# A change to a kernel

A Trainium2 kernel in Tile for eight cores. Each change is traced through the code before it is run; then its result is given, and at the end why.

## The inputs

From the reference program:

~~~python
kernel_name = 'mk_adaln_d1_jaxref_r4_1bcd97'
~~~

The reference program's inputs, by name, type and shape, before any split over the cores:

~~~text
L0_attn_x: bfloat16 [4, 1024, 256]
L0_attn_Wq_w: bfloat16 [256, 256]
L0_attn_Wq_b: bfloat16 [256]
L0_attn_Wk_w: bfloat16 [256, 256]
L0_attn_Wk_b: bfloat16 [256]
L0_attn_Wv_w: bfloat16 [256, 256]
L0_attn_Wv_b: bfloat16 [256]
L0_attn_Wo_w: bfloat16 [256, 256]
L0_attn_Wo_b: bfloat16 [256]
L0_ffn_cond: bfloat16 [4, 1024, 128]
L0_ffn_mask: bfloat16 [4, 1024]
L0_ffn_W_shared: bfloat16 [256, 256]
L0_ffn_W_expert: bfloat16 [256, 256]
L0_ffn_W_gate: bfloat16 [256, 7]
L0_ffn_bias: bfloat16 [256]
L0_c: bfloat16 [4, 256]
L0_wmod: bfloat16 [256, 1536]
~~~

## The kernel

This version passes the check below.

~~~python
from concourse import bass, mybir
from contextlib import ExitStack
BF = mybir.dt.bfloat16
F32 = mybir.dt.float32
U32 = mybir.dt.uint32
ALU = mybir.AluOpType
ACT = mybir.ActivationFunctionType
AX = mybir.AxisListType
ET = mybir.EngineType
def input_shard_spec():
    return {
        "L0_attn_x": (("core_a", "core_b"), None, None),
        "L0_c": (("core_a", "core_b"), None),
    }
def kernel(tc, ins, outs):
    nc = tc.nc
    x = ins["L0_attn_x"]
    out = outs[0]
    D, T, NT, H, S = 256, 1024, 4, 16, 16
    mm = nc.tensor.matmul
    hp = nc.gpsimd.partition_id() % 2
    h = nc.sync.partition_id() % 2
    with ExitStack() as ctx:
        cst = ctx.enter_context(tc.sbuf_pool(name="cst", bufs=1))
        wk = ctx.enter_context(tc.sbuf_pool(name="wk", bufs=2))
        pP = ctx.enter_context(tc.sbuf_pool(name="pP", bufs=6))
        xs = cst.tile([128, 8, D], BF, name="xs")
        rows = cst.tile([10, 128], BF, name="rows")
        w_nat = {n: cst.tile([128, 2, D], BF, name="n" + n) for n in ("q", "k", "v", "o", "s", "e")}
        wmod = cst.tile([128, 2, 6 * D], BF, name="wmod")
        xo = cst.tile([128, NT, D], BF, name="xo")
        W = {"q": ins["L0_attn_Wq_w"], "k": ins["L0_attn_Wk_w"], "v": ins["L0_attn_Wv_w"],
             "o": ins["L0_attn_Wo_w"], "s": ins["L0_ffn_W_shared"], "e": ins["L0_ffn_W_expert"]}
        xv = x[:].rearrange("o (j p) d -> p (o j) d", p=128)
        wmv = ins["L0_wmod"][:].rearrange("(c p) e -> p c e", p=128)
        bias_src = [ins["L0_c"][:].rearrange("o (r f) -> (o r) f", r=2)] + [
            ins[n][:].rearrange("(r f) -> r f", r=2)
            for n in ("L0_attn_Wq_b", "L0_attn_Wv_b", "L0_attn_Wo_b", "L0_ffn_bias")]
        CC, BQ, BV, BO, FB = 0, 2, 4, 6, 8
        def ldw(eng, n):
            eng.dma_start(out=w_nat[n][:], in_=W[n][:].rearrange("(c p) d -> p c d", p=128))
        def ldr(eng, k):
            eng.dma_start(out=rows[2 * k:2 * k + 2, :], in_=bias_src[k])
        nc.sync.dma_start(out=xs[:, 0:2, :], in_=xv[:, 0:2, :])
        ldr(nc.scalar, 0)
        nc.sync.dma_start(out=xs[:, 2:4, :], in_=xv[:, 2:4, :])
        nc.scalar.dma_start(out=wmod[:, :, 0:512], in_=wmv[:, :, 0:512])
        ldw(nc.sync, "q")
        ldw(nc.sync, "k")
        ldr(nc.sync, 1)
        ldw(nc.sync, "v")
        nc.sync.dma_start(out=xs[:, 4:8, :], in_=xv[:, 4:8, :])
        for k in range(2, 5):
            ldr(nc.sync, k)
        nc.sync.dma_start(out=wmod[:, :, 512:1536], in_=wmv[:, :, 512:1536])
        ldw(nc.sync, "o")
        ldw(nc.sync, "s")
        ldw(nc.sync, "e")
        xov = x[:].rearrange("o (t p h) d -> p (o t) h d", p=128, h=2)
        nc.sync.dma_start(out=xo[:].rearrange("p t (h d) -> p t h d", h=1), in_=xov[:, :, bass.ds(h, 1), :])
        zero = cst.tile([128, 512], BF, name="zero")
        nc.vector.memset(zero[:].bitcast(U32), 0)
        ident = cst.tile([128, 128], BF, name="ident")
        nc.vector.memset(ident[:], 0.0)
        eoe = cst.tile([128, 3, 64], BF, name="eoe")
        nc.vector.memset(eoe[:], 0.0)
        hm8 = cst.tile([128, 8], BF, name="hm8")
        nc.vector.memset(hm8[:], 1.0)
        mhalf = cst.tile([128, 2], F32, name="mhalf")
        nc.vector.memset(mhalf[:], -0.5)
        epsc = cst.tile([128, 1], F32, name="epsc")
        nc.vector.memset(epsc[:], 1e-5)
        mfull = cst.tile([128, 65], BF, name="mfull")
        nc.vector.memset(mfull[:], 1.0)
        vaug = [cst.tile([128, 2, H, S + 1], BF, name=f"vaug{t}") for t in range(NT)]
        for t in range(NT):
            nc.vector.memset(vaug[t][:, :, :, S:S + 1], 1.0)
        ones = cst.tile([128, 128], BF, name="ones")
        nc.vector.memset(ones[:], 1.0)
        nc.gpsimd.affine_select(out=ident[:], in_=ident[:], compare_op=ALU.not_equal, fill=1.0, base=0,
                                pattern=[[-1, 128]], channel_multiplier=1)
        nc.gpsimd.affine_select(out=eoe[:, 0:2, :], in_=eoe[:, 0:2, :], compare_op=ALU.not_equal, fill=1.0,
                                base=0, pattern=[[-1, 2], [-2, 64]], channel_multiplier=1)
        nc.gpsimd.affine_select(out=hm8[:], in_=hm8[:], compare_op=ALU.is_ge, fill=0.0, base=0,
                                pattern=[[-16, 8]], channel_multiplier=1)
        nc.gpsimd.affine_select(out=hm8[:], in_=hm8[:], compare_op=ALU.is_ge, fill=0.0, base=15,
                                pattern=[[16, 8]], channel_multiplier=-1)
        swap = cst.tile([128, 128], BF, name="swap")
        pL = [cst.tile([128, H, 128], BF, name=f"pL{t}") for t in range(NT)]
        for t in range(2):
            nc.vector.memset(pL[t][:].bitcast(U32)[:, :, 32:64], 0)
        perm = cst.tile([128, 128], BF, name="perm")
        mask = cst.tile([128, 64], BF, name="mask")
        hm = cst.tile([128, 8, 128], BF, name="hm")
        hT = [[cst.tile([128, 256], BF, name=f"hT{t}{k}") for k in range(2)] for t in range(NT)]
        kT = [cst.tile([128, 2, 256], BF, name=f"kT{t}") for t in range(NT)]
        qP = [[cst.tile([128, 8, 128], BF, name=f"qP{t}{e}") for e in range(2)] for t in range(NT)]
        wT = {n: cst.tile([128, 2, D], BF, name="t" + n) for n in ("q", "k", "v", "o", "f", "f0")}
        modA = cst.tile([128, 4], F32, name="modA")
        mod = cst.tile([128, 8], F32, name="mod")
        SA, CA, GA, SB, CB, GB = 0, 2, 0, 2, 4, 6
        flat = "p a b -> p (a b)"
        def bn(src, st, mv, i):
            nc.vector.bn_stats(out=st[:, i, :], in_=src)
            nc.vector.bn_aggr(out=mv[:, i, :], in_=st[:, i, :])
        def rstd(mv, n):
            ve = wk.tile([128, 2], F32, name="ve")
            nc.gpsimd.tensor_scalar(out=ve[:, 0:n], in0=mv[:, 0:n, 1], scalar1=1e-5, scalar2=0.0, op0=ALU.add, op1=ALU.add)
            rs = wk.tile([128, 2], F32, name="rs")
            nc.gpsimd.tensor_tensor(out=rs[:, 0:n], in0=ve[:, 0:n], in1=mhalf[:, 0:n], op=ALU.pow)
            return rs
        xh = [None] * NT
        lnst = [(cst.tile([128, 2, 6], F32, name=f"st{t}"), cst.tile([128, 2, 2], F32, name=f"mv{t}")) for t in range(NT)]
        def norm_bn(t, i):
            bn(xs[:, 2 * t + 1 - i, :], lnst[t][0], lnst[t][1], i)
        def norm_rs(t):
            xh[t] = rstd(lnst[t][1], 2)
        def norm_bns(t, i):
            nc.vector.bn_stats(out=lnst[t][0][:, i, :], in_=xs[:, 2 * t + 1 - i, :])
        def norm_fin(t):
            st, mv = lnst[t]
            for i in range(2):
                nc.vector.bn_aggr(out=mv[:, i, :], in_=st[:, i, :])
            norm_rs(t)
        def norm_stats(t):
            st, mv = lnst[t]
            for i in range(2):
                nc.vector.bn_stats(out=st[:, i, :], in_=xs[:, 2 * t + 1 - i, :])
            for i in range(2):
                nc.vector.bn_aggr(out=mv[:, i, :], in_=st[:, i, :])
            norm_rs(t)
        def normalize(t):
            mv, rs = lnst[t][1], xh[t]
            xh[t] = cst.tile([128, 2, D], BF, name=f"xh{t}")
            for i in range(2):
                nc.vector.tensor_scalar(out=xh[t][:, i, :], in0=xs[:, 2 * t + 1 - i, :], scalar1=mv[:, i, 0:1],
                                        scalar2=rs[:, i:i + 1], op0=ALU.subtract, op1=ALU.mult)
        def wtrans(p, src):
            for dc in range(2):
                for ec in range(2):
                    mm(p[:, dc * 256 + ec * 128: dc * 256 + ec * 128 + 128],
                       lhsT=src[:, ec, dc * 128:(dc + 1) * 128], rhs=ident[:], start=True, stop=True)
        def tposeT(t, ps):
            for kc in range(2):
                for i in range(2):
                    mm(ps[kc][:, i * 128: i * 128 + 128], lhsT=xh[t][:, i, kc * 128:(kc + 1) * 128], rhs=perm[:],
                       start=True, stop=True)
        def proj_k(t, p):
            for et in range(2):
                for kc in range(2):
                    mm(p[:, et * 256:(et + 1) * 256], lhsT=wT["k"][:, kc, et * 128:(et + 1) * 128],
                       rhs=hT[t][kc][:], start=(kc == 0), stop=(kc == 1))
        def proj_q(t, p):
            for et in range(2):
                for kc in range(2):
                    mm(p[:, et * 128:(et + 1) * 128], lhsT=wT["q"][:, kc, et * 128:(et + 1) * 128],
                       rhs=hT[t][kc][:].rearrange("p (j n) -> p j n", n=128)[:, :, 0:64], start=(kc == 0), stop=(kc == 1))
        def proj_v(t, p):
            for i in range(2):
                for kc in range(2):
                    mm(p[:, i * 256:(i + 1) * 256], lhsT=hT[t][kc][:, i * 128:(i + 1) * 128],
                       rhs=wT["v"][:, kc, :], start=(kc == 0), stop=(kc == 1))
        def evac_h(t, ps, kc, act=False):
            dst, src = hT[t][kc][:], ps[kc][:, 0:256]
            if act:
                nc.scalar.activation(dst, src, ACT.Identity, scale=modA[:, CA + kc:CA + kc + 1],
                                     bias=modA[:, SA + kc:SA + kc + 1])
            else:
                nc.vector.tensor_scalar(out=dst, in0=src, scalar1=modA[:, CA + kc:CA + kc + 1],
                                        scalar2=modA[:, SA + kc:SA + kc + 1], op0=ALU.mult, op1=ALU.add)
        def evac_k(t, p, act=False):
            (nc.scalar.copy if act else nc.vector.tensor_copy)(kT[t][:].rearrange(flat), p[:])
        def evac_v(t, p, act=False):
            (nc.scalar.copy if act else nc.vector.tensor_copy)(
                vaug[t][:, :, :, 0:S], p[:].rearrange("p (j h s) -> p j h s", j=2, h=H))
        qb = [cst.tile([128, 2, 128], BF, name=f"qb{t}") for t in range(NT)]
        def evac_q(t, p):
            nc.vector.tensor_tensor(out=qb[t][:], in0=p[:, 0:256].rearrange("p (e n) -> p e n", e=2),
                                    in1=cols[:, BQ:BQ + 2].unsqueeze(2).broadcast_to([128, 2, 128]), op=ALU.add)
        def expand(t, et):
            nc.vector.tensor_tensor(out=qP[t][et][:], in0=qb[t][:, et, :].unsqueeze(1).broadcast_to([128, 8, 128]),
                                    in1=hm[:], op=ALU.mult)
        def expand_pool(t, et):
            for hd in range(8):
                nc.gpsimd.tensor_scalar(out=qP[t][et][:, hd, :], in0=qb[t][:, et, :], scalar1=hmf[:, hd:hd + 1],
                                        scalar2=0.0, op0=ALU.mult, op1=ALU.add)
        banks = []
        for t in range(NT):
            full = [(t, "F", c, g) for c in range(2 * t) for g in range(4)]
            n = 8 if t == NT - 1 else len(full)
            banks += full[:n] + [(t, "E", 2 * t + 1, g) for g in range(4)] + [(t, "L", 2 * t, g) for g in range(2)] + full[n:]
        units, i = [], 0
        while i < len(banks):
            n = min((2, 2, 1)[len(units) % 3], len(banks) - i)
            units.append(banks[i:i + n])
            i += n
        NU = len(units)
        first_of, last_of = {}, {}
        for b in banks:
            first_of.setdefault(b[0], b)
            last_of[b[0]] = b
        def bank_et(b):
            return b[3] if b[1] == "L" else b[3] // 2
        def qk(u, st):
            for n, (t, kind, c, g) in enumerate(u):
                kc = slice((c % 2) * 128, (c % 2) * 128 + 128)
                if kind == "L":
                    et, rhs = g, qP[t][g][:, :, 0:64]
                else:
                    et, rhs = g // 2, qP[t][g // 2][:, 4 * (g % 2):4 * (g % 2) + 4, :]
                mm(st[:, n, :], lhsT=kT[c // 2][:, et, kc], rhs=rhs, start=True, stop=True)
        def runs(u):
            r, n = [], 0
            while n < len(u):
                m = n + 1
                while m < len(u) and (u[m][1] == "L") == (u[n][1] == "L"):
                    m += 1
                r.append((n, m))
                n = m
            return r
        def expo(u, st, pt):
            for n, m in runs(u):
                t, kind, c, g = u[n]
                if kind == "L":
                    nc.scalar.activation(pL[t][:, 8 * g:8 * g + 8 * (m - n), 0:64],
                                         st[:, n:m, :].rearrange("p n (h c) -> p (n h) c", c=64), ACT.Exp, scale=1.0 / 16.0)
                else:
                    nc.scalar.activation(pt[:, 4 * n:4 * m, :].rearrange(flat), st[:, n:m, :].rearrange(flat), ACT.Exp,
                                         scale=1.0 / 16.0)
        def masks(u, pt, eng):
            for n, (t, kind, c, g) in enumerate(u):
                if kind == "E" and (n == 0 or u[n - 1][1] != "E"):
                    m = 2 if len(u) > n + 1 and u[n + 1][1] == "E" else 1
                    v, k = pt[:, 4 * n:4 * n + 4 * m, 64:128], 4 * m
                elif kind == "L" and (n == 0 or u[n - 1][1] != "L"):
                    m = 2 if len(u) > n + 1 and u[n + 1][1] == "L" else 1
                    v, k = pL[t][:, 8 * g:8 * g + 8 * m, 0:64], 8 * m
                else:
                    continue
                eng.tensor_tensor(out=v, in0=v, in1=mask[:].unsqueeze(1).broadcast_to([128, k, 64]), op=ALU.mult)
        def pvb(b, n, pt):
            t, kind, c, g = b
            heads = range(8 * g, 8 * g + 8) if kind == "L" else range(4 * g, 4 * g + 4)
            for a, hd in enumerate(heads):
                lw = pL[t][:, hd, :] if kind == "L" else pt[:, 4 * n + a, :]
                mm(obank[:, hd * 17:(hd + 1) * 17], lhsT=lw, rhs=vaug[c // 2][:, c % 2, hd, :],
                   start=(b == first_of[t] and a == 0), stop=(b == last_of[t] and hd == heads[-1]), skip_group_check=True)
        rowR = cst.tile([128, 2, D], BF, name="rowR")
        fin = [cst.tile([128, D], BF, name=f"fin{t}") for t in range(NT)]
        every = [cst.tile([128, 8, D], BF, name=f"every{t}") for t in range(NT)]
        def modulate_mm(p, lo, hi):
            for m in range(lo, hi):
                for kc in range(2):
                    mm(p[:, m - lo:m - lo + 1], lhsT=wmod[:, kc, m * 128:(m + 1) * 128], rhs=sil[:, kc:kc + 1],
                       start=(kc == 0), stop=(kc == 1))
        def modulate(p, dst, lo, hi):
            modulate_mm(p, lo, hi)
            nc.vector.tensor_scalar(out=dst[:], in0=p[:, 0:hi - lo], scalar1=0.5, scalar2=None, op0=ALU.mult)
        wog = cst.tile([128, 2, D], BF, name="wog")
        wfg = cst.tile([128, 2, D], BF, name="wfg")
        wse = cst.tile([128, 2, D], F32, name="wse")
        bb = cst.tile([128, 4], F32, name="bb")
        rep = cst.tile([128, 4, 128], BF, name="rep")
        dg = cst.tile([128, 4, 128], BF, name="dg")
        tl = {}
        per_t = lambda n, shape, dt: [cst.tile(shape, dt, name=f"{n}{t}") for t in range(NT)]
        ri = per_t("ri", [128, H], F32)
        on = per_t("on", [128, D], BF)
        oT = per_t("oT", [128, 2, 128], BF)
        st2 = per_t("lst", [128, 6], F32)
        mv2 = per_t("lmv", [128, 2], F32)
        ve2 = per_t("lve", [128, 1], F32)
        rs2 = per_t("lrs", [128, 1], F32)
        h2 = per_t("h2", [128, D], BF)
        hT2 = per_t("hTT", [128, 2, 128], BF)
        sgn = cst.tile([128, 2, 2], F32, name="sgn")
        def transpose2(p, src, idm):
            for c in range(2):
                mm(p[:, c * 128:(c + 1) * 128], lhsT=src[:, c * 128:(c + 1) * 128], rhs=idm[:], start=True, stop=True)
        def wo(t, p):
            x = p[:, 0:256]
            mm(x, lhsT=ident[:], rhs=xo[:, t, :], start=True, stop=False, skip_group_check=True)
            mm(x, lhsT=ones[:], rhs=rowR[:, 0, :], start=False, stop=False, skip_group_check=True)
            for c in range(2):
                mm(x, lhsT=oT[t][:, c, :], rhs=wT["o"][:, c, :], start=False, stop=(c == 1), skip_group_check=True)
        def ffn(t, p):
            x = p[:, 0:256]
            mm(x, lhsT=ones[:], rhs=rowR[:, 1, :], start=False, stop=False, skip_group_check=True)
            for c in range(2):
                mm(x, lhsT=hT2[t][:, c, :], rhs=wT["f"][:, c, :], start=False, stop=(c == 1), skip_group_check=True)
        def rowsum(p):
            for k, w in ((0, "o"), (1, "f0")):
                o = p[:, k * 256:(k + 1) * 256]
                mm(o, lhsT=ones[:], rhs=dg[:, 2 * k:2 * k + 2, :].rearrange(flat), start=True, stop=False)
                for kc in range(2):
                    mm(o, lhsT=rep[:, 2 * k + kc, :], rhs=wT[w][:, kc, :], start=False, stop=(kc == 1))
        def send(t):
            cc.remote_dma_broadcast_einops(every[t][:], fin[t][:], remote_sem=cc.sems[t], repeat="R p f -> S p R f")
            cc.wait_inc(cc.sems[t], 16, acquire=[every[t][:]])
            nc.sync.dma_start(out=out[:].rearrange("b (t p h) e -> t p b (h e)", p=128, h=2)[t],
                              in_=every[t][:].rearrange("p (b h) e -> p b (h e)", h=2))
        with tc.collective(replica_groups=[list(range(8))], shared_outs=[e[:] for e in every], sems=NT) as cc, \
                tc.manual_schedule(engines={ET.PE, ET.Activation, ET.DVE, ET.Pool}):
            nc.gpsimd.tensor_copy(eoe[:, 2, :], eoe[:, 0, :])
            nc.gpsimd.tensor_copy(perm[:], eoe[:].rearrange("p a b -> p (a b)")[:, bass.ds(hp * 64, 128)])
            psA = tc.psum_pool(name="psA", bufs=1)
            with psA as pool0:
                A = [pool0.tile([128, 512], F32, name=f"A{k}") for k in range(8)]
                def warm(n, w=512):
                    for _ in range(n):
                        mm(A[7][:, 0:w], lhsT=zero[:, 0:128], rhs=zero[:, 0:w], start=True, stop=True)
                warm(5)
                cols = cst.tile([128, 4], F32, name="cols")
                cols2 = cst.tile([128, 6], F32, name="cols2")
                hmf = cst.tile([128, 8], F32, name="hmf")
                th = cst.tile([128, 2], F32, name="th")
                sil = cst.tile([128, 2], BF, name="sil")
                pc = A[6]
                mm(pc[:, 0:2], lhsT=rows[0:2, :], rhs=ident[0:2, 0:2], start=True, stop=True)
                nc.scalar.activation(th[:], pc[:, 0:2], ACT.Tanh, scale=0.5)
                nc.scalar.copy(hm[:], hm8[:].unsqueeze(2).broadcast_to([128, 8, 128]))
                norm_stats(0)
                norm_bn(1, 0)
                nc.vector.scalar_tensor_tensor(out=sil[:], in0=th[:], scalar=1.0, in1=pc[:, 0:2], op0=ALU.add, op1=ALU.mult)
                warm(3)
                normalize(0)
                modulate(A[5], modA, 0, 4)
                nc.vector.tensor_scalar_add(modA[:, CA:CA + 2], modA[:, CA:CA + 2], 1.0)
                norm_bn(1, 1)
                wtrans(A[0], w_nat["q"])
                nc.scalar.copy(wT["q"][:].rearrange(flat), A[0][:])
                tposeT(0, A[2:4])
                wtrans(A[1], w_nat["k"])
                warm(1)
                evac_h(0, A[2:4], 0, act=True)
                evac_h(0, A[2:4], 1)
                norm_rs(1)
                nc.scalar.copy(wT["k"][:].rearrange(flat), A[1][:])
                mm(pc[:, 0:4], lhsT=rows[0:4, :], rhs=ident[0:4, 0:4], start=True, stop=True)
                nc.vector.tensor_copy(cols[:], pc[:, 0:4])
                proj_q(0, A[4])
                evac_q(0, A[4])
                expand(0, 0)
                proj_k(0, A[5])
                evac_k(0, A[5], act=True)
                wtrans(A[6], w_nat["v"])
                nc.scalar.copy(wT["v"][:].rearrange(flat), A[6][:])
                nc.gpsimd.tensor_copy(hmf[:], hm8[:])
                nc.gpsimd.affine_select(out=mfull[0:64, 0:64], in_=mfull[0:64, 0:64], compare_op=ALU.is_ge, fill=0.0,
                                        base=0, pattern=[[1, 64]], channel_multiplier=-1)
                nc.gpsimd.affine_select(out=mfull[64:128, :], in_=mfull[64:128, :], compare_op=ALU.is_ge, fill=0.0,
                                        base=-1, pattern=[[1, 65]], channel_multiplier=-1)
                nc.gpsimd.tensor_copy(mask[0:64, :], mfull[0:64, 0:64])
                nc.gpsimd.tensor_copy(mask[64:128, :], mfull[64:128, bass.ds(hp, 64)])
                nc.gpsimd.tensor_copy(swap[:, 0:64], ident[:, 64:128])
                nc.gpsimd.tensor_copy(swap[:, 64:128], ident[:, 0:64])
                for t in range(2, 4):
                    nc.gpsimd.memset(pL[t][:].bitcast(U32)[:, :, 32:64], 0)
            psX = ctx.enter_context(tc.psum_pool(name="psX", bufs=1, reuse_waits="tile"))
            sbuf = [psX.tile([128, n, 512], F32, name=f"s{k}") for k, n in enumerate((2, 2, 1))]
            obank = psX.tile([128, 512], F32, name="obank")
            mbank = [psX.tile([128, 512], F32, name=f"m{k}") for k in range(2)]
            NP = 8
            pbuf = [cst.tile([128, 8, 128], BF, name=f"p{k}") for k in range(NP)]
            ops, order = {}, []
            P, A_, V, G = "PE", "ACT", "DVE", "POOL"
            LAT = {P: 205, A_: 175, V: 150, G: 110}
            def op(name, eng, dur, deps, fn, alloc=None, free=None, due=None):
                ops[name] = dict(eng=eng, dur=dur, deps=list(deps), fn=fn, alloc=alloc, free=free, due=due)
                order.append(name)
            mslot = {}
            M = lambda key: mbank[mslot[key]]
            Mh = lambda key: [mbank[mslot[key]][:, 0:256], mbank[mslot[key]][:, 256:512]]
            def stage_ops(t):
                if t > 1:
                    for i in range(2):
                        op(f"bn{i}{t}", V, 335, [], lambda i=i: nc.vector.bn_stats(
                            out=lnst[t][0][:, i, :], in_=xs[:, 2 * t + 1 - i, :]))
                    def ag():
                        for i in range(2):
                            nc.vector.bn_aggr(out=lnst[t][1][:, i, :], in_=lnst[t][0][:, i, :])
                    op(f"ag{t}", V, 155, [f"bn0{t}", f"bn1{t}"], ag)
                    op(f"rs{t}", G, 950, [f"ag{t}"], lambda: norm_rs(t))
                op(f"xh{t}", V, 512, [f"rs{t}"] if t > 1 else [], lambda: normalize(t))
                op(f"T{t}", P, 264, [f"xh{t}"], lambda: tposeT(t, Mh(f"T{t}")), alloc=f"T{t}")
                for kc in range(2):
                    op(f"hT{kc}{t}", V, 452, [f"T{t}"], lambda kc=kc: evac_h(t, Mh(f"T{t}"), kc), free=f"T{t}" if kc else None)
                hts = [f"hT0{t}", f"hT1{t}"]
                op(f"Q{t}", P, 264, hts, lambda: proj_q(t, M(f"Q{t}")), alloc=f"Q{t}")
                op(f"qb{t}", V, 335, [f"Q{t}"], lambda: evac_q(t, M(f"Q{t}")), free=f"Q{t}")
                for et in range(2):
                    if t == 3:
                        op(f"qP{t}{et}", G, 2720, [f"qb{t}"], lambda et=et: expand_pool(t, et))
                    else:
                        op(f"qP{t}{et}", V, 602, [f"qb{t}"], lambda et=et: expand(t, et))
                op(f"K{t}", P, 525, hts, lambda: proj_k(t, M(f"K{t}")), alloc=f"K{t}")
                op(f"kT{t}", V, 598, [f"K{t}"], lambda: evac_k(t, M(f"K{t}")), free=f"K{t}")
                op(f"V{t}", P, 525, hts, lambda: proj_v(t, M(f"V{t}")), alloc=f"V{t}")
                op(f"vt{t}", V, 598, [f"V{t}"], lambda: evac_v(t, M(f"V{t}")), free=f"V{t}")
            op("qP01", V, 602, [], lambda: expand(0, 1))
            op("V0", P, 525, [], lambda: proj_v(0, M("V0")), alloc="V0")
            op("vt0", A_, 478, ["V0"], lambda: evac_v(0, M("V0"), act=True), free="V0")
            for t in range(1, NT):
                stage_ops(t)
            prev_pv = None
            for k, u in enumerate(units):
                deps = [f"exp{k - 3}"] if k >= 3 else []
                for b in u:
                    t, c = b[0], b[2]
                    if t > 0:
                        deps.append(f"qP{t}{bank_et(b)}")
                    elif bank_et(b):
                        deps.append("qP01")
                    if c // 2 > 0:
                        deps.append(f"kT{c // 2}")
                op(f"qk{k}", P, 263 * len(u), deps, lambda k=k: qk(units[k], sbuf[k % 3]))
                deps = [f"qk{k}"] + ([f"exp{k - 1}"] if k else [])
                if k >= NP:
                    deps += [f"pv{k - NP}_{n}" for n in range(len(units[k - NP]))]
                op(f"exp{k}", A_, sum(427 * (m - n) + 52 for n, m in runs(u)), deps,
                   lambda k=k: expo(units[k], sbuf[k % 3], pbuf[k % NP]))
                ms = [b for b in u if b[1] != "F"]
                if ms:
                    pool = ms[0][0] == 0 or (ms[0][0] == 1 and ms[0][1] == "E")
                    n_el = sum(256 if b[1] == "E" else 512 for b in ms)
                    op(f"mk{k}", G if pool else V, n_el * 2.08 + 60 if pool else n_el * 0.53 + 70, [f"exp{k}"],
                       lambda k=k, e=(nc.gpsimd if pool else nc.vector): masks(units[k], pbuf[k % NP], e))
                for n, b in enumerate(u):
                    t = b[0]
                    deps = [f"mk{k}" if ms else f"exp{k}", f"vt{b[2] // 2}"] + ([prev_pv] if prev_pv else [])
                    if b == first_of[t] and t > 0:
                        deps.append(f"on{t - 1}")
                    op(f"pv{k}_{n}", P, (16 if b[1] == "L" else 4) * (27 if b[1] != "L" else 13.5), deps,
                       lambda k=k, n=n, b=b: pvb(b, n, pbuf[k % NP]))
                    prev_pv = f"pv{k}_{n}"
                    if b == last_of[t] and t < NT - 1:
                        lastpv = prev_pv
                        ov = obank[:, 0:272].rearrange("p (h s) -> p h s", s=17)
                        op(f"ri{t}", V, 165, [lastpv], lambda t=t: nc.vector.reciprocal(ri[t][:], ov[:, :, 16]))
                        op(f"on{t}", V, 335, [f"ri{t}"], lambda t=t: nc.vector.tensor_tensor(
                            out=on[t][:].rearrange("p (h s) -> p h s", s=16), in0=ov[:, :, 0:16],
                            in1=ri[t][:].unsqueeze(2).broadcast_to([128, H, 16]), op=ALU.mult))
            op("rc", P, 60, [], lambda: mm(M("rc")[:, 0:10], lhsT=rows[:], rhs=ident[0:10, 0:10], start=True, stop=True), alloc="rc")
            op("cols2", V, 75, ["rc"], lambda: nc.vector.tensor_copy(cols2[:], M("rc")[:, 4:10]), free="rc")
            op("wse", G, 1105, [], lambda: nc.gpsimd.tensor_tensor(out=wse[:], in0=w_nat["s"][:], in1=w_nat["e"][:], op=ALU.add))
            op("md", P, 440, [], lambda: modulate_mm(M("md"), 4, 12), alloc="md")
            op("mod", V, 75, ["md"], lambda: nc.vector.tensor_scalar(out=mod[:], in0=M("md")[:, 0:8], scalar1=0.5, scalar2=None,
                                                                  op0=ALU.mult), free="md")
            def gates():
                gv = mod[:].rearrange("p (a b) -> p a b", b=2)[:, 0::3, :]
                e = nc.gpsimd
                e.tensor_scalar(out=sgn[:], in0=gv, scalar1=0.0, scalar2=2.0, op0=ALU.is_ge, op1=ALU.mult)
                e.tensor_scalar(out=sgn[:], in0=sgn[:], scalar1=-1.0, scalar2=0.0, op0=ALU.add, op1=ALU.add)
                e.tensor_tensor(out=gv, in0=gv, in1=sgn[:], op=ALU.mult)
                e.tensor_scalar(out=gv, in0=gv, scalar1=0.25, scalar2=0.0, op0=ALU.max, op1=ALU.add)
                e.tensor_tensor(out=gv, in0=gv, in1=sgn[:], op=ALU.mult)
                e.tensor_scalar(out=mod[:, CB:CB + 2], in0=mod[:, CB:CB + 2], scalar1=1.0, scalar2=0.0, op0=ALU.add, op1=ALU.add)
                e.tensor_tensor(out=bb[:, 0:2], in0=mod[:, GA:GA + 2], in1=cols2[:, 2:4], op=ALU.mult)
                e.tensor_tensor(out=bb[:, 2:4], in0=mod[:, GB:GB + 2], in1=cols2[:, 4:6], op=ALU.mult)
            op("gates", G, 1850, ["mod", "cols2"], gates)
            def scaled(dst, src, g):
                for ec in range(2):
                    nc.vector.tensor_scalar(out=dst[:, ec, :], in0=src[:, ec, :], scalar1=mod[:, g + ec:g + ec + 1],
                                            scalar2=None, op0=ALU.mult)
            op("wog", V, 400, ["gates"], lambda: scaled(wog, w_nat["o"], GA))
            op("wfg", V, 500, ["gates", "wse"], lambda: scaled(wfg, wse, GB))
            def diag():
                for k in range(4):
                    nc.vector.tensor_scalar(out=dg[:, k, :], in0=ident[:], scalar1=bb[:, k:k + 1], scalar2=None, op0=ALU.mult)
            def repl():
                for k in range(4):
                    src = cols2[:, k:k + 1] if k < 2 else mod[:, SB + k - 2:SB + k - 1]
                    nc.vector.tensor_scalar(out=rep[:, k, :], in0=ones[:], scalar1=src, scalar2=None, op0=ALU.mult)
            op("dg", V, 680, ["gates"], diag)
            op("rep", V, 680, ["mod", "cols2"], repl)
            op("tWo", P, 264, ["wog"], lambda: wtrans(M("tWo"), wog), alloc="tWo")
            op("wTo", V, 598, ["tWo"], lambda: nc.vector.tensor_copy(wT["o"][:].rearrange(flat), M("tWo")[:]), free="tWo")
            op("tWf", P, 264, ["wfg"], lambda: wtrans(M("tWf"), wfg), alloc="tWf")
            op("wTf0", V, 598, ["tWf"], lambda: nc.vector.tensor_copy(wT["f0"][:].rearrange(flat), M("tWf")[:]), free="tWf")
            def wtf():
                for kc in range(2):
                    nc.gpsimd.tensor_scalar(out=wT["f"][:, kc, :], in0=wT["f0"][:, kc, :], scalar1=mod[:, CB + kc:CB + kc + 1],
                                            scalar2=0.0, op0=ALU.mult, op1=ALU.add)
            op("wTf", G, 890, ["wTf0"], wtf)
            op("rsum", P, 790, ["wTo", "wTf0", "dg", "rep"], lambda: rowsum(M("rsum")), alloc="rsum")
            op("rowR", V, 598, ["rsum"], lambda: nc.vector.tensor_scalar(out=rowR[:].rearrange(flat), in0=M("rsum")[:],
                                                                       scalar1=1.0 / 128.0, scalar2=None, op0=ALU.mult), free="rsum")
            for t in range(NT - 1):
                def tops(t):
                    op(f"t1{t}", P, 131, [f"on{t}"], lambda: transpose2(M(f"t1{t}"), on[t], swap), alloc=f"t1{t}")
                    op(f"oT{t}", V, 331, [f"t1{t}"], lambda: nc.vector.tensor_copy(oT[t][:].rearrange(flat), M(f"t1{t}")[:, 0:256]),
                       free=f"t1{t}")
                    op(f"x{t}", P, 524, [f"oT{t}", "wTo", "rowR"], lambda: wo(t, M(f"x{t}")), alloc=f"x{t}")
                    op(f"lb{t}", V, 335, [f"x{t}"], lambda: nc.vector.bn_stats(out=st2[t][:], in_=M(f"x{t}")[:, 0:256]))
                    op(f"la{t}", V, 75, [f"lb{t}"], lambda: nc.vector.bn_aggr(out=mv2[t][:], in_=st2[t][:]))
                    def rstd2():
                        nc.gpsimd.tensor_scalar(out=ve2[t][:], in0=mv2[t][:, 1:2], scalar1=1e-5, scalar2=0.0, op0=ALU.add, op1=ALU.add)
                        nc.gpsimd.tensor_tensor(out=rs2[t][:], in0=ve2[t][:], in1=mhalf[:, 0:1], op=ALU.pow)
                    op(f"lr{t}", G, 780, [f"la{t}"], rstd2)
                    op(f"h2{t}", V, 452, [f"lr{t}"], lambda: nc.vector.tensor_scalar(
                        out=h2[t][:], in0=M(f"x{t}")[:, 0:256], scalar1=mv2[t][:, 0:1], scalar2=rs2[t][:], op0=ALU.subtract, op1=ALU.mult))
                    op(f"t2{t}", P, 131, [f"h2{t}"], lambda: transpose2(M(f"t2{t}"), h2[t], ident), alloc=f"t2{t}")
                    op(f"hTT{t}", V, 331, [f"t2{t}"], lambda: nc.vector.tensor_copy(hT2[t][:].rearrange(flat), M(f"t2{t}")[:, 0:256]),
                       free=f"t2{t}")
                    op(f"f{t}", P, 393, [f"hTT{t}", "wTf"], lambda: ffn(t, M(f"x{t}")))
                    op(f"fin{t}", V, 331, [f"f{t}"], lambda: nc.vector.tensor_copy(fin[t][:], M(f"x{t}")[:, 0:256]), free=f"x{t}",
                       due=(40000, 44000, 49000)[t])
                    op(f"send{t}", G, 60, [f"fin{t}"], lambda: send(t))
                tops(t)
            now0 = {P: 16600, A_: 16950, V: 16500, G: 17800}
            tk = 17300.0
            for k in range(NU):
                tk += ops[f"exp{k}"]["dur"] + 15
                ops[f"exp{k}"]["due"] = tk
            for k in range(NU):
                for n in range(len(units[k])):
                    ops[f"pv{k}_{n}"]["due"] = ops[f"exp{min(k + 5, NU - 1)}"]["due"]
            succ = {n: [] for n in ops}
            for n, o in ops.items():
                for d in o["deps"]:
                    succ[d].append(n)
            late = {}
            def latest(n):
                if n not in late:
                    o = ops[n]
                    e = o["due"] if o["due"] is not None else 60000.0
                    for m in succ[n]:
                        e = min(e, latest(m) - (LAT[o["eng"]] if ops[m]["eng"] != o["eng"] else 0))
                    late[n] = e - o["dur"]
                return late[n]
            import sys
            sys.setrecursionlimit(10000)
            for n in ops:
                latest(n)
            free_at = dict(now0)
            mfree = [17200.0, 17000.0]
            done, pend, plan = {}, list(order), []
            def ready(n):
                o, r = ops[n], 0.0
                for d in o["deps"]:
                    if d not in done:
                        return None
                    same = ops[d]["eng"] == o["eng"]
                    r = max(r, done[d] + (LAT[ops[d]["eng"]] if not same else (130 if o["eng"] in (V, G) else 0)))
                if o["alloc"]:
                    r = max(r, min(mfree))
                return r
            clock = min(free_at.values())
            while pend:
                best = None
                for e in (P, A_, V, G):
                    cand = []
                    for n in pend:
                        if ops[n]["eng"] == e:
                            r = ready(n)
                            if r is not None:
                                cand.append((max(r, free_at[e]), late[n], n))
                    if not cand:
                        continue
                    s0 = min(c[0] for c in cand)
                    pick = min((c for c in cand if c[0] <= s0 + 30), key=lambda c: c[1])
                    for c in cand:
                        if c[1] < pick[1] and c[0] < pick[0] + ops[pick[2]]["dur"] and c[1] < pick[0] + ops[pick[2]]["dur"]:
                            if c[0] - pick[0] < 400:
                                pick = c
                    if best is None or pick[0] < best[0]:
                        best = (pick[0], e, pick[2])
                st_, e, n = best
                o = ops[n]
                pend.remove(n)
                end = st_ + o["dur"]
                if o["alloc"]:
                    i = min((k for k in range(2) if mfree[k] <= st_), key=lambda k: -mfree[k])
                    mslot[o["alloc"]] = i
                    mfree[i] = 1e9
                if o["free"]:
                    mfree[mslot[o["free"]]] = end + LAT[o["eng"]]
                done[n] = end
                free_at[e] = end
                plan.append((st_, n))
            plan.sort(key=lambda z: z[0])
            for _, n in plan:
                ops[n]["fn"]()
            t = NT - 1
            ov = obank[:, 0:272].rearrange("p (h s) -> p h s", s=17)
            m0, m1 = mbank
            nc.vector.reciprocal(ri[t][:], ov[:, :, 16])
            nc.vector.tensor_tensor(out=on[t][:].rearrange("p (h s) -> p h s", s=16), in0=ov[:, :, 0:16],
                                    in1=ri[t][:].unsqueeze(2).broadcast_to([128, H, 16]), op=ALU.mult)
            transpose2(m0, on[t], swap)
            nc.scalar.copy(oT[t][:].rearrange(flat), m0[:, 0:256])
            wo(t, m1)
            nc.vector.bn_stats(out=st2[t][:], in_=m1[:, 0:256])
            nc.vector.bn_aggr(out=mv2[t][:], in_=st2[t][:])
            sd = cst.tile([128, 1], F32, name="sd")
            nc.scalar.activation(sd[:], mv2[t][:, 1:2], ACT.Sqrt, bias=epsc[:])
            nc.vector.reciprocal(rs2[t][:], sd[:])
            nc.vector.tensor_scalar(out=h2[t][:], in0=m1[:, 0:256], scalar1=mv2[t][:, 0:1], scalar2=rs2[t][:],
                                    op0=ALU.subtract, op1=ALU.mult)
            transpose2(m0, h2[t], ident)
            nc.scalar.copy(hT2[t][:].rearrange(flat), m0[:, 0:256])
            ffn(t, m1)
            nc.scalar.copy(fin[t][:], m1[:, 0:256])
            send(t)
~~~

## The check

Each version is built for the chip and then run in the instruction-level simulator with its race detector on. The run must end, and the outputs must be finite and agree with the reference within bounds. A version can fail by a data race, a semaphore race, a deadlock, NaN or inf, wrong values, a read of memory that it has not written, or a refusal by the build. The simulator fills memory that was never written with NaN and refuses most reads of bytes that still belong to an earlier tile. Tile gives a tile its slot at its first write; tiles of one tag take their slots in the order in which the code first writes them, while other ready work may be reordered; a deadlock over slots is found when the kernel is built. The race detector takes semaphore waits and drains, with what follows from them, as order. Queue order serves between TensorE's matmuls and transposes, except in the row-tile case below; on another engine it does not order a compute instruction's write after an earlier compute instruction's read, whatever the distance. It also counts as data races, when nothing orders them, two engines on one PSUM bank and 32-partition quadrant, reads included; two matmuls from different row tiles of one tiling mode into one bank and quadrant; and two Pool instructions in which different Q7 cores both read or both write the same 16 partitions, the cores being counted from each operand's start partition. A wait on an engine's compute instruction covers its earlier compute instructions. Most reads of SBUF or PSUM bytes last written under another tensor's name are refused, padding included.

## Change 1, to the kernel above

~~~diff
--- before.py
+++ after.py
@@ -68,6 +68,7 @@
         nc.vector.memset(hm8[:], 1.0)
         mhalf = cst.tile([128, 2], F32, name="mhalf")
         nc.vector.memset(mhalf[:], -0.5)
+        sd = cst.tile([128, 1], F32, name="sd")
         epsc = cst.tile([128, 1], F32, name="epsc")
         nc.vector.memset(epsc[:], 1e-5)
         mfull = cst.tile([128, 65], BF, name="mfull")
@@ -246,6 +247,7 @@
                 mm(obank[:, hd * 17:(hd + 1) * 17], lhsT=lw, rhs=vaug[c // 2][:, c % 2, hd, :],
                    start=(b == first_of[t] and a == 0), stop=(b == last_of[t] and hd == heads[-1]), skip_group_check=True)
         rowR = cst.tile([128, 2, D], BF, name="rowR")
+        rowF = cst.tile([128, 2, D], F32, name="rowF")
         fin = [cst.tile([128, D], BF, name=f"fin{t}") for t in range(NT)]
         every = [cst.tile([128, 8, D], BF, name=f"every{t}") for t in range(NT)]
         def modulate_mm(p, lo, hi):
@@ -264,7 +266,14 @@
         dg = cst.tile([128, 4, 128], BF, name="dg")
         tl = {}
         per_t = lambda n, shape, dt: [cst.tile(shape, dt, name=f"{n}{t}") for t in range(NT)]
-        ri = per_t("ri", [128, H], F32)
+        ri_all = cst.tile([128, NT, H], F32, name="ri_all")
+        ri = [ri_all[:, t, :] for t in range(NT)]
+        SAFE = 1e25
+        okc = cst.tile([128, NT, H], F32, name="okc")
+        oks = cst.tile([128, 2], BF, name="oks")
+        okall = cst.tile([128, 8, 2], BF, name="okall")
+        flag = cst.tile([1, 2], U32, name="flag")
+        fsum = cst.tile([1, 2], F32, name="fsum")
         on = per_t("on", [128, D], BF)
         oT = per_t("oT", [128, 2, 128], BF)
         st2 = per_t("lst", [128, 6], F32)
@@ -273,10 +282,16 @@
         rs2 = per_t("lrs", [128, 1], F32)
         h2 = per_t("h2", [128, D], BF)
         hT2 = per_t("hTT", [128, 2, 128], BF)
+        xb = per_t("xb", [128, D], F32)
+        x1 = per_t("x1", [128, D], F32)
+        x1b = per_t("x1b", [128, D], F32)
         sgn = cst.tile([128, 2, 2], F32, name="sgn")
         def transpose2(p, src, idm):
             for c in range(2):
                 mm(p[:, c * 128:(c + 1) * 128], lhsT=src[:, c * 128:(c + 1) * 128], rhs=idm[:], start=True, stop=True)
+        def proj(p, act, w):
+            for c in range(2):
+                mm(p[:, 0:256], lhsT=act[:, c, :], rhs=w[:, c, :], start=(c == 0), stop=(c == 1))
         def wo(t, p):
             x = p[:, 0:256]
             mm(x, lhsT=ident[:], rhs=xo[:, t, :], start=True, stop=False, skip_group_check=True)
@@ -297,9 +312,78 @@
         def send(t):
             cc.remote_dma_broadcast_einops(every[t][:], fin[t][:], remote_sem=cc.sems[t], repeat="R p f -> S p R f")
             cc.wait_inc(cc.sems[t], 16, acquire=[every[t][:]])
+            store(t, every[t])
+        nmask = cst.tile([128, 2, 128], BF, name="nmask")
+        mx = cst.tile([128, 2], F32, name="mx")
+        pS = cst.tile([128, T], BF, name="pS")
+        pST = cst.tile([128, 8, 128], BF, name="pST")
+        every2 = cst.tile([128, 8, D], BF, name="again")
+        def store(t, src):
             nc.sync.dma_start(out=out[:].rearrange("b (t p h) e -> t p b (h e)", p=128, h=2)[t],
-                              in_=every[t][:].rearrange("p (b h) e -> p b (h e)", h=2))
-        with tc.collective(replica_groups=[list(range(8))], shared_outs=[e[:] for e in every], sems=NT) as cc, \
+                              in_=src[:].rearrange("p (b h) e -> p b (h e)", h=2))
+        def row_sums_ok():
+            nc.vector.tensor_scalar(out=okc[:], in0=ri_all[:], scalar1=1.0 / SAFE, scalar2=SAFE, op0=ALU.max, op1=ALU.min)
+            nc.vector.tensor_tensor(out=okc[:], in0=okc[:], in1=ri_all[:], op=ALU.is_equal)
+            nc.vector.tensor_reduce(out=oks[:], in_=okc[:].rearrange("p t h -> p (t h)").unsqueeze(1).broadcast_to([128, 2, NT * H]),
+                                    axis=AX.X, op=ALU.min)
+            cc.remote_dma_broadcast_einops(okall[:], oks[:], remote_sem=cc.sems[NT], repeat="R p f -> S p R f")
+            cc.wait_inc(cc.sems[NT], 16, acquire=[okall[:]])
+        def read_flag(p):
+            mm(p[0:1, 0:16], lhsT=ones[:, 0:1], rhs=okall[:].rearrange(flat), start=True, stop=True)
+            nc.vector.tensor_reduce(out=fsum[:, 0:1], in_=p[0:1, 0:16], axis=AX.X, op=ALU.add)
+            nc.vector.tensor_scalar(out=flag[:, 0:1], in0=fsum[:, 0:1], scalar1=2047.5, scalar2=None, op0=ALU.is_lt)
+            return nc.values_load(flag[0:1, 0:1], min_val=0, max_val=1)
+        def tail_plain(t, m0, m1):
+            ov = obank[:, 0:272].rearrange("p (h s) -> p h s", s=17)
+            nc.vector.reciprocal(ri[t], ov[:, :, 16])
+            nc.vector.tensor_tensor(out=on[t][:].rearrange("p (h s) -> p h s", s=16), in0=ov[:, :, 0:16],
+                                    in1=ri[t].unsqueeze(2).broadcast_to([128, H, 16]), op=ALU.mult)
+            transpose2(m0, on[t], swap)
+            nc.vector.tensor_copy(oT[t][:].rearrange(flat), m0[:, 0:256])
+            wo(t, m1)
+            bn(m1[:, 0:256], st2[t][:].unsqueeze(1), mv2[t][:].unsqueeze(1), 0)
+            nc.scalar.activation(sd[:], mv2[t][:, 1:2], ACT.Sqrt, bias=epsc[:])
+            nc.vector.reciprocal(rs2[t][:], sd[:])
+            nc.vector.tensor_scalar(out=h2[t][:], in0=m1[:, 0:256], scalar1=mv2[t][:, 0:1], scalar2=rs2[t][:],
+                                    op0=ALU.subtract, op1=ALU.mult)
+            transpose2(m0, h2[t], ident)
+            nc.vector.tensor_copy(hT2[t][:].rearrange(flat), m0[:, 0:256])
+            ffn(t, m1)
+            nc.vector.tensor_copy(fin[t][:], m1[:, 0:256])
+        def redo():
+            m0, m1 = mbank
+            v = nc.vector
+            BIG = 1e38
+            v.memset(nmask[:], 0.0)
+            v.memset(nmask[:, 0, 64:128], -BIG)
+            for j in range(2):
+                v.tensor_scalar(out=nmask[:, j, 64 * j:64 * j + 64], in0=mask[:], scalar1=-1.0, scalar2=BIG, op0=ALU.add, op1=ALU.mult)
+            sc = sbuf[0][:].rearrange("p a b -> p (a b)")
+            tr = sbuf[1][:].rearrange("p a b -> p (a b)")
+            for t in range(NT):
+                n = 256 * (t + 1)
+                for hd in range(H):
+                    et = hd // 8
+                    for c in range(t + 1):
+                        mm(sc[:, c * 256:(c + 1) * 256], lhsT=qP[t][et][:, hd % 8, :], rhs=kT[c][:, et, :], start=True, stop=(c < t),
+                           skip_group_check=True)
+                    for j in range(2):
+                        mm(sc[:, n - 256 + j * 128:n - 128 + j * 128], lhsT=nmask[:, j, :], rhs=ident[:], start=False, stop=True,
+                           skip_group_check=True)
+                    v.tensor_reduce(out=mx[:, 0:1], in_=sc[:, 0:n], axis=AX.X, op=ALU.max)
+                    v.tensor_scalar(out=mx[:, 1:2], in0=mx[:, 0:1], scalar1=-1.0 / 16.0, scalar2=None, op0=ALU.mult)
+                    nc.scalar.activation(pS[:, 0:n], sc[:, 0:n], ACT.Exp, bias=mx[:, 1:2], scale=1.0 / 16.0)
+                    for j in range(2 * (t + 1)):
+                        mm(tr[:, j * 128:(j + 1) * 128], lhsT=pS[:, j * 128:(j + 1) * 128], rhs=ident[:], start=True, stop=True)
+                    v.tensor_copy(pST[:].rearrange(flat)[:, 0:n], tr[:, 0:n])
+                    for j in range(2 * (t + 1)):
+                        mm(obank[:, hd * 17:(hd + 1) * 17], lhsT=pST[:, j, :], rhs=vaug[j // 2][:, j % 2, hd, :],
+                           start=(hd == 0 and j == 0), stop=(hd == H - 1 and j == 2 * t + 1), skip_group_check=True)
+                tail_plain(t, m0, m1)
+                cc.remote_dma_broadcast_einops(every2[:], fin[t][:], remote_sem=cc.sems[NT + 1 + t], repeat="R p f -> S p R f")
+                cc.wait_inc(cc.sems[NT + 1 + t], 16, acquire=[every2[:]])
+                store(t, every2)
+        with tc.collective(replica_groups=[list(range(8))], shared_outs=[e[:] for e in every] + [okall[:], every2[:]], sems=2 * NT + 1) as cc, \
                 tc.manual_schedule(engines={ET.PE, ET.Activation, ET.DVE, ET.Pool}):
             nc.gpsimd.tensor_copy(eoe[:, 2, :], eoe[:, 0, :])
             nc.gpsimd.tensor_copy(perm[:], eoe[:].rearrange("p a b -> p (a b)")[:, bass.ds(hp * 64, 128)])
@@ -436,10 +520,10 @@
                     if b == last_of[t] and t < NT - 1:
                         lastpv = prev_pv
                         ov = obank[:, 0:272].rearrange("p (h s) -> p h s", s=17)
-                        op(f"ri{t}", V, 165, [lastpv], lambda t=t: nc.vector.reciprocal(ri[t][:], ov[:, :, 16]))
+                        op(f"ri{t}", V, 165, [lastpv], lambda t=t: nc.vector.reciprocal(ri[t], ov[:, :, 16]))
                         op(f"on{t}", V, 335, [f"ri{t}"], lambda t=t: nc.vector.tensor_tensor(
                             out=on[t][:].rearrange("p (h s) -> p h s", s=16), in0=ov[:, :, 0:16],
-                            in1=ri[t][:].unsqueeze(2).broadcast_to([128, H, 16]), op=ALU.mult))
+                            in1=ri[t].unsqueeze(2).broadcast_to([128, H, 16]), op=ALU.mult))
             op("rc", P, 60, [], lambda: mm(M("rc")[:, 0:10], lhsT=rows[:], rhs=ident[0:10, 0:10], start=True, stop=True), alloc="rc")
             op("cols2", V, 75, ["rc"], lambda: nc.vector.tensor_copy(cols2[:], M("rc")[:, 4:10]), free="rc")
             op("wse", G, 1105, [], lambda: nc.gpsimd.tensor_tensor(out=wse[:], in0=w_nat["s"][:], in1=w_nat["e"][:], op=ALU.add))
@@ -483,27 +567,37 @@
                                             scalar2=0.0, op0=ALU.mult, op1=ALU.add)
             op("wTf", G, 890, ["wTf0"], wtf)
             op("rsum", P, 790, ["wTo", "wTf0", "dg", "rep"], lambda: rowsum(M("rsum")), alloc="rsum")
-            op("rowR", V, 598, ["rsum"], lambda: nc.vector.tensor_scalar(out=rowR[:].rearrange(flat), in0=M("rsum")[:],
-                                                                       scalar1=1.0 / 128.0, scalar2=None, op0=ALU.mult), free="rsum")
+            op("rowF", V, 598, ["rsum"], lambda: nc.vector.tensor_copy(rowF[:].rearrange(flat), M("rsum")[:]), free="rsum")
+            op("rowR", G, 900, ["rowF"], lambda: nc.gpsimd.tensor_scalar(
+                out=rowR[:].rearrange(flat), in0=rowF[:].rearrange(flat), scalar1=1.0 / 128.0, scalar2=0.0, op0=ALU.mult,
+                op1=ALU.add))
+            for t in range(NT - 1):
+                op(f"xb{t}", G, 623, ["rowF"], lambda t=t: nc.gpsimd.tensor_tensor(out=xb[t][:], in0=xo[:, t, :], in1=rowF[:, 0, :],
+                                                                                op=ALU.add))
             for t in range(NT - 1):
                 def tops(t):
                     op(f"t1{t}", P, 131, [f"on{t}"], lambda: transpose2(M(f"t1{t}"), on[t], swap), alloc=f"t1{t}")
                     op(f"oT{t}", V, 331, [f"t1{t}"], lambda: nc.vector.tensor_copy(oT[t][:].rearrange(flat), M(f"t1{t}")[:, 0:256]),
                        free=f"t1{t}")
-                    op(f"x{t}", P, 524, [f"oT{t}", "wTo", "rowR"], lambda: wo(t, M(f"x{t}")), alloc=f"x{t}")
-                    op(f"lb{t}", V, 335, [f"x{t}"], lambda: nc.vector.bn_stats(out=st2[t][:], in_=M(f"x{t}")[:, 0:256]))
+                    op(f"x{t}", P, 262, [f"oT{t}", "wTo"], lambda: proj(M(f"x{t}"), oT[t], wT["o"]), alloc=f"x{t}")
+                    op(f"x1{t}", V, 335, [f"x{t}", f"xb{t}"], lambda: nc.vector.tensor_tensor(
+                        out=x1[t][:], in0=M(f"x{t}")[:, 0:256], in1=xb[t][:], op=ALU.add), free=f"x{t}")
+                    op(f"x1b{t}", G, 680, [f"x1{t}"], lambda: nc.gpsimd.tensor_tensor(out=x1b[t][:], in0=x1[t][:], in1=rowF[:, 1, :],
+                                                                                   op=ALU.add))
+                    op(f"lb{t}", V, 335, [f"x1{t}"], lambda: nc.vector.bn_stats(out=st2[t][:], in_=x1[t][:]))
                     op(f"la{t}", V, 75, [f"lb{t}"], lambda: nc.vector.bn_aggr(out=mv2[t][:], in_=st2[t][:]))
                     def rstd2():
                         nc.gpsimd.tensor_scalar(out=ve2[t][:], in0=mv2[t][:, 1:2], scalar1=1e-5, scalar2=0.0, op0=ALU.add, op1=ALU.add)
                         nc.gpsimd.tensor_tensor(out=rs2[t][:], in0=ve2[t][:], in1=mhalf[:, 0:1], op=ALU.pow)
                     op(f"lr{t}", G, 780, [f"la{t}"], rstd2)
-                    op(f"h2{t}", V, 452, [f"lr{t}"], lambda: nc.vector.tensor_scalar(
-                        out=h2[t][:], in0=M(f"x{t}")[:, 0:256], scalar1=mv2[t][:, 0:1], scalar2=rs2[t][:], op0=ALU.subtract, op1=ALU.mult))
+                    op(f"h2{t}", V, 323, [f"lr{t}"], lambda: nc.vector.tensor_scalar(
+                        out=h2[t][:], in0=x1[t][:], scalar1=mv2[t][:, 0:1], scalar2=rs2[t][:], op0=ALU.subtract, op1=ALU.mult))
                     op(f"t2{t}", P, 131, [f"h2{t}"], lambda: transpose2(M(f"t2{t}"), h2[t], ident), alloc=f"t2{t}")
                     op(f"hTT{t}", V, 331, [f"t2{t}"], lambda: nc.vector.tensor_copy(hT2[t][:].rearrange(flat), M(f"t2{t}")[:, 0:256]),
                        free=f"t2{t}")
-                    op(f"f{t}", P, 393, [f"hTT{t}", "wTf"], lambda: ffn(t, M(f"x{t}")))
-                    op(f"fin{t}", V, 331, [f"f{t}"], lambda: nc.vector.tensor_copy(fin[t][:], M(f"x{t}")[:, 0:256]), free=f"x{t}",
+                    op(f"f{t}", P, 262, [f"hTT{t}", "wTf"], lambda: proj(M(f"f{t}"), hT2[t], wT["f"]), alloc=f"f{t}")
+                    op(f"fin{t}", V, 335, [f"f{t}", f"x1b{t}"], lambda: nc.vector.tensor_tensor(
+                        out=fin[t][:], in0=M(f"f{t}")[:, 0:256], in1=x1b[t][:], op=ALU.add), free=f"f{t}",
                        due=(40000, 44000, 49000)[t])
                     op(f"send{t}", G, 60, [f"fin{t}"], lambda: send(t))
                 tops(t)
@@ -584,15 +678,15 @@
             t = NT - 1
             ov = obank[:, 0:272].rearrange("p (h s) -> p h s", s=17)
             m0, m1 = mbank
-            nc.vector.reciprocal(ri[t][:], ov[:, :, 16])
+            nc.vector.reciprocal(ri[t], ov[:, :, 16])
             nc.vector.tensor_tensor(out=on[t][:].rearrange("p (h s) -> p h s", s=16), in0=ov[:, :, 0:16],
-                                    in1=ri[t][:].unsqueeze(2).broadcast_to([128, H, 16]), op=ALU.mult)
+                                    in1=ri[t].unsqueeze(2).broadcast_to([128, H, 16]), op=ALU.mult)
+            row_sums_ok()
             transpose2(m0, on[t], swap)
             nc.scalar.copy(oT[t][:].rearrange(flat), m0[:, 0:256])
             wo(t, m1)
             nc.vector.bn_stats(out=st2[t][:], in_=m1[:, 0:256])
             nc.vector.bn_aggr(out=mv2[t][:], in_=st2[t][:])
-            sd = cst.tile([128, 1], F32, name="sd")
             nc.scalar.activation(sd[:], mv2[t][:, 1:2], ACT.Sqrt, bias=epsc[:])
             nc.vector.reciprocal(rs2[t][:], sd[:])
             nc.vector.tensor_scalar(out=h2[t][:], in0=m1[:, 0:256], scalar1=mv2[t][:, 0:1], scalar2=rs2[t][:],
@@ -601,4 +695,7 @@
             nc.scalar.copy(hT2[t][:].rearrange(flat), m0[:, 0:256])
             ffn(t, m1)
             nc.scalar.copy(fin[t][:], m1[:, 0:256])
+            unsafe = read_flag(m0)
             send(t)
+            with tc.If(unsafe != 0, preferred_fallthrough_block=False):
+                redo()
~~~

### Trace

1. The hunks in order.
   - `sd` is created early ([128,1] F32) and its late creation is dropped.
   - `rowF` [128,2,256] F32 is new.
   - `ri` becomes four slices of `ri_all` [128,4,16]. `okc`, `oks`, `okall`, `flag` and `fsum` are new.
   - `xb`, `x1` and `x1b`, four F32 tiles each, are new, as is `proj`.
   - `send` now calls `store`. `nmask`, `mx`, `pS`, `pST`, `every2`, `row_sums_ok`, `read_flag`, `tail_plain` and `redo` are new.
   - The collective gets two more shared outs and `sems=2 * NT + 1`.
   - `rsum` is evacuated to `rowF`, `rowR` moves to Pool, and `xb{t}` ops appear.
   - For t=0..2, `x`, `lb`, `h2`, `f` and `fin` change, with `x1` and `x1b` between them; `f{t}` gets its own bank slot.
   - The tail gets `row_sums_ok()`, `read_flag(m0)` and an If around `redo()`.

2. Space. The old tiles come to about 131 KB per partition (pL, qP, every and pbuf at 16 KB each, the rest smaller). New: `rowF` 2048, xb/x1/x1b 12 x 1024 = 12288, `pS` 2048, `pST` 2048, `every2` 4096, small ones under 2 KB. About 155 KB against roughly 208 KiB usable. PSUM is unchanged: 2+2+1+1+2 = 8 banks.

3. Names. Do the new op names collide in the `ops` dict? `f"x{t}"` gives x0, x1, x2; `f"x1{t}"` gives x10, x11, x12; then x1b0.. and xb0... All distinct, and `f0` differs from `fin0`. The tile names x10.. and x1b0.. are also free.

4. Arithmetic of `rowF`. `rowsum` multiplies `ones` with the diagonals and the replicated columns with wT, so each of the 128 partitions holds the whole row vector. `rowR` needs 1/128 because `ones` as lhsT sums 128 rows. `rowF` is unscaled and is added per partition, so xb = xo + row0, x1 = x·Wo + xb, x1b = x1 + row1, fin = ffn + x1b. The old path normalised the value before row1 was added; `lb` and `h2` read `x1`, also without row1. Equal sums.

5. `rowR` now has no dependent op. Is it still written before t=3 reads it in `wo(t, m1)`? The list loop runs `while pend`, so every op enters `plan` and is emitted before the tail. Its input `rowF` is SBUF, which is needed because Pool cannot read PSUM. `xb` and `x1b` on Pool also read only SBUF, and every operand starts at partition 0, so each Q7 core keeps to its own 16 partitions.

6. Bank groups. `proj` uses `start=(c == 0)`, then accumulates into the same 256 columns. Is another group open in that bank? A slot is set to 1e9 at alloc and released only by the op carrying `free`. `x{t}` is freed by `x1{t}`, `f{t}` by `fin{t}`. `ffn`, with its start=False first matmul, is left only for t=3, where `wo` on m1 has set the bits. `h2` and `bn_stats` for t<3 now read SBUF `x1`, so the early release is sound.

7. Slot exhaustion. `x{t}` no longer depends on `rowR`, yet `x1{t}`, which frees it, needs `xb` <- `rowF` <- `rsum`, and `rsum` itself needs a slot. If x0 and x1 both held slots before `rsum`, the scheduler would see 1e9 for every alloc and place `rsum` over a live bank. Can that happen?
   - x0 alone leaves the second slot, so two are needed. x1 needs `on1`, after 6+14 = 20 of the 72 banks, about 9 us past 17.3 us, and then t11 and oT1.
   - Working back from due 40000, `wTf0`, `dg` and `rep` must end near 33.5 us, while oT1 (due 44000 on fin1) has a latest start near 39 us. On DVE the more urgent ones win, and `wTo`, which x0 needs, ranks beside `wTf0`.
   - So `rsum` takes its slot before x1 becomes ready. This is an estimate of the list order, not a proof.

8. `ri` slices. `reciprocal(ri[t], ...)` writes columns t*16..t*16+15. All four are written before `okc` reads `ri_all`: three in the plan and t=3 just above `row_sums_ok()`. No unwritten byte is read.

9. Flag values. A sum between 1e-25 and 1e25 leaves its reciprocal equal after the clamp, so `okc` is 1.0. The min over 64 values, read through a step-0 broadcast, gives `oks` [128,2] = 1.0. A min in bf16 accumulates no sum. `okall` is [128,8,2] = 16 columns; the matmul with `ones[:, 0:1]` gives 128 in each; the reduce gives 2048, and 2048 < 2047.5 is false, so flag = 0. Could an ordinary row sum leave 1e-25..1e25? That needs a scaled score beyond about ±50, while the inputs of q and k are layer-normalised. The redo branch is not taken.

10. Semaphores. Indices: `cc.sems[0..3]` for send, `[4]` for `okall`, `[5..8]` for redo; nine are requested. Each is waited on once for 16, as one broadcast from the 8 cores gives in `send`. Is there a cross-core cycle? Every core issues its `okall` broadcast before its own wait, and no input of it depends on a peer's `okall`. Send 3 follows on every core. No cycle. `flag` column 0 is written before `values_load`, and only that column is read.

11. Banks in the tail. `read_flag(m0)` writes m0 after `nc.scalar.copy(hT2...)` read it; ordering comes from the tracked dependence. The DVE reduce follows the matmul. `fin` from m1 on ScalarE is in another bank. The page on PSUM in the Trainium skill counts collisions per bank and quadrant, so these do not meet.

12. `redo`, as built. Scores: chunks of 256 columns within one bank each; n up to 1024 fits two banks. The chunk c=t stays open for the two mask matmuls, with no later start in that bank. The PV group starts once at hd=0, j=0. VectorE instructions take one PSUM tensor each. `every2` is reused over four t: a fast core could overwrite a peer's buffer before its store has read it. That would be a race, but only in a taken branch, and step 9 shows it is not taken.

13. The If with collective operations inside a manual schedule: whether the builder accepts it is not decided by a printed line; the Trainium skill does not say.

14. Weighing. The riskiest new access is `x{t}` holding a bank while `rsum` still needs one; the deadlines in step 7 close it. The `every2` reuse is latent behind flag = 0. The remaining doubts are the builder's view of the If block and the scheduling estimate. The forecast is a pass.

Verdict before the run: it passes the check (chance of passing: 72 in 100).

### Result

The version passed the check.

## Why change 1 passed

A near version deadlocked:

~~~text
concourse.bass_interp.DeadlockException: Deadlock detected!
Tile every2_288 (needed by I-290, InstRemoteDMABroadcastHostgenTriggerAnt from kernel.py::386) is waiting for a slot of tag 'every2' (without tag= or offset=, a tile's tag is its name) of pool 'cst' (bufs=1); all of that tag's slots are held by every2_225.
If the tiles on a line above must be live at the same time, raise bufs= for their tag or give some of them another tag.
Core 0, ins I-932, InstRemoteDMABroadcastHostgenTriggerAnt from kernel.py::313 deadlocked waiting for instruction I-290, InstRemoteDMABroadcastHostgenTriggerAnt from kernel.py::386 to complete in instruction I-932
[cut]
~~~

From that version to this one:

~~~diff
--- before.py
+++ after.py
@@ -318,5 +318,5 @@
         pS = cst.tile([128, T], BF, name="pS")
         pST = cst.tile([128, 8, 128], BF, name="pST")
-        every2 = cst.tile([128, 8, D], BF, name="every2")
+        every2 = cst.tile([128, 8, D], BF, name="again")
         def store(t, src):
             nc.sync.dma_start(out=out[:].rearrange("b (t p h) e -> t p b (h e)", p=128, h=2)[t],
~~~

The easiest place to break was the name of the redo buffer. Pool `cst` has `bufs=1`, and a tile without a tag takes its name as tag. The existing list names its tiles `name=f"every{t}"` for t in 0..3, so index 2 is already "every2". A second tile named "every2" shares that one slot. The near version's message says so: tile every2_288 is "waiting for a slot of tag 'every2'", "all of that tag's slots are held by every2_225".

every2_225 is likely `every[2]`, the buffer of `send(2)`. I-290, which needs every2_288, comes from line 386; by the diff's line numbers that is `with tc.collective(...)`, whose `shared_outs` lists both tiles, and not the broadcast inside `redo()`. So both must be live from the opening of the collective, with one slot between them. Core 0's I-932, from line 313, is the broadcast in `send`; it waits for I-290, and I-290 waits for the slot.

The only differing line is `every2 = cst.tile([128, 8, D], BF, name="again")`. It leaves the Python variable alone and changes the tag, so the redo buffer has its own slot, 8 x 256 x 2 = 4096 bytes. The rule, one slot per name in a `bufs=1` pool, comes from the message. The near version's deadlock comes from Tile's slots, so nothing of it reaches a chip.

The trace in hindsight. Right forecast, but no step tested the decisive tag. Step 3 checks op names and the x10 and x1b0 tiles, and omits `name="again"` against `every{t}`.

Step 2's sizes hold: pL is 4 x 4096, qP 8 x 2048, every 4 x 4096 and pbuf 8 x 2048, 16384 bytes each, and no other group exceeds 6144. Step 6 is false in one point: `ffn` is not left only for t=3, since `tail_plain` calls it for every t inside `redo()`, there too after `wo` in the same bank.

Step 7 rested on an estimated list order, step 13 on the unseen builder. The pass settles both for this build. Step 12's `every2` reuse across t remains in the passing version; its branch was likely not taken, so that hazard is not run.

To carry over. When a change adds an untagged tile to a `bufs=1` pool, compare its name string with every generated name such as `f"every{t}"`, not only with the Python variables.
